# A change to a kernel

A Trainium2 kernel in raw Bass. Each change is traced through the code before it is run; then its result is given, and at the end why.

## The inputs

From the reference program:

~~~python
kernel_name = 'mk_seq_preln_d2_jaxref_r8_2044e9'
~~~

The reference program's inputs, by name, type and shape:

~~~text
L0_attn_hidden_states: float32 [8, 256, 128]
L0_attn_W_qkv: float32 [2048, 128]
L0_attn_conv_w: float32 [2048, 1, 4]
L0_attn_W_z: float32 [1024, 128]
L0_attn_W_b: float32 [16, 128]
L0_attn_W_a: float32 [16, 128]
L0_attn_dt_bias: float32 [16]
L0_attn_A_log: float32 [16]
L0_attn_norm_weight: float32 [64]
L0_attn_W_out: float32 [128, 1024]
L0_ffn_gate_w: float32 [8, 128]
L0_ffn_gate_b: float32 [8]
L0_ffn_w1: float32 [8, 128, 176]
L0_ffn_b1: float32 [8, 176]
L0_ffn_w3: float32 [8, 128, 176]
L0_ffn_b3: float32 [8, 176]
L0_ffn_w2: float32 [8, 176, 128]
L0_ffn_b2: float32 [8, 128]
L0_ffn_sw1: float32 [128, 176]
L0_ffn_sb1: float32 [176]
L0_ffn_sw3: float32 [128, 176]
L0_ffn_sb3: float32 [176]
L0_ffn_sw2: float32 [176, 128]
L0_ffn_sb2: float32 [128]
L1_attn_ln1_g: float32 [128]
L1_attn_ln1_b: float32 [128]
L1_attn_ln2_g: float32 [128]
L1_attn_ln2_b: float32 [128]
L1_attn_Wqkv: float32 [128, 384]
L1_attn_Wo: float32 [128, 128]
L1_attn_W1: float32 [128, 512]
L1_attn_b1: float32 [512]
L1_attn_W2: float32 [512, 128]
L1_attn_b2: float32 [128]
L1_ffn_shared_up: float32 [1, 128, 512]
L1_ffn_shared_down: float32 [1, 512, 128]
L1_ffn_routed_up: float32 [8, 128, 512]
L1_ffn_routed_down: float32 [8, 512, 128]
L1_ffn_router_w: float32 [128, 8]
~~~

## The kernel

This version passes the check below. Parts that the changes do not touch are left out, as marked.

~~~python
from contextlib import ExitStack
import numpy as np
import concourse.bass as bass
from concourse import mybir
F32 = mybir.dt.float32
BF16 = mybir.dt.bfloat16
ALU = mybir.AluOpType
ACT = mybir.ActivationFunctionType
X_AXIS = mybir.AxisListType.X
XY_AXIS = mybir.AxisListType.XY
P = 128
SEQS, SEQ = 8, 256
CH = SEQ // P
PAIRS, G = SEQS // 2, 2 * CH
KH, VH, DH = 8, 16, 64
QK_TILES, V_TILES = 4, 8
MIX = 2 * QK_TILES + V_TILES
NP = MIX // 2
TAPS = 4
BATCH = 4
NB = VH // BATCH
BLOCK = 32
QUADS = P // BLOCK
HEADS = CH * VH
# ... lines 25 to 55 left out
MERGE64 = (7, 5, 6, 7)
INV_STEPS = 2 * BLOCK - 2
PAIR_BANK = (0, 1, 3, 4, 2, 4, 2, 4)
KK_BANKS = ((3, 4), (5, 6))
# ... lines 60 to 65 stand in the diff
DOWN0 = (4, 0, 2, 4)
ARENA = 44032
AT_MIX, AT_REST = 11520, 13568
AT_PAIR = AT_MIX + UP0 * P
def constants():
# ... lines 71 to 76 left out
    theta = np.arange(SEQ, dtype=np.float32)[:, None] * inv_freq[None, :].astype(np.float32)
    cos, sin = np.repeat(np.cos(theta), 2, 1), np.repeat(np.sin(theta), 2, 1)
    sin[:, 0::2] *= -1
    for j in range(CH):
        for q, scale in enumerate((AD ** -0.5, 1.0)):
            at = (j * 2 + q) * AD
            c[:, C_COS + at:C_COS + at + AD] = cos[j * P:(j + 1) * P] * scale
            c[:, C_SIN + at:C_SIN + at + AD] = sin[j * P:(j + 1) * P] * scale
# ... lines 85 to 90 left out
        self.engine, self.sem, self.seq, self.per_seq, self.n = engine, sem, seq, per_seq, 0
# ... lines 92 to 97 left out
def program(nc, t, out):
    with ExitStack() as ctx:
# ... lines 100 to 110 left out
        conv_w = sb("conv_w", [P, MIX, TAPS])
# ... lines 112 to 137 left out
        def carve(phase, shape, at=None):
# ... lines 139 to 148 left out
        at = carve(1, [HEADS, P])
        atc = carve(1, [HEADS, BLOCK])
        inv = carve(1, [BLOCK, BLOCK])
        inv_tmp = carve(1, [256])
        tt = carve(1, [HEADS, 2 * BLOCK])
        xs32 = carve(1, [HEADS, BLOCK])
# ... lines 155 to 160 stand in the diff
        a_wqkv = carve(1, [3 * P], at=a_w)
        a_wo = carve(1, [P], at=a_w + 3 * P)
        a_w1 = carve(1, [HT1 * P], at=a_w + 4 * P)
        a_w2 = carve(1, [HT1, P], at=a_w + 8 * P)
        assert a_w + 12 * P <= AT_MIX
        w_mix = carve(1, [MIX * P])
        w1 = carve(1, [UP0 * P], at=AT_MIX)
        assert taken[1] == AT_REST
        w_z = carve(1, [VH * DH])
        mix_qk = [carve(1, [2 * QK_TILES, SEQ])]
        mix_v = carve(1, [V_TILES, SEQ])
        hT3 = carve(1, [3, SEQ])
        dm = [carve(1, [HEADS, P])]
        w_out = carve(1, [V_TILES, P])
        mix_qk.append(carve(1, [2 * QK_TILES, SEQ]))
        hz = carve(1, [3, VH, DH])
# ... lines 177 to 187 left out
        um = carve(1, [HEADS, P])
        k_tok = carve(1, [QK_TILES, P])
        v_tok = carve(1, [CH, VH, DH])
        eps = carve(1, [VH, DH])
        w_eps = carve(1, [VH, DH])
        state = carve(1, [QK_TILES, P])
        kstate = w_eps
        qstate = carve(1, [VH, DH])
# ... lines 196 to 198 left out
        o_rstd = sb("o_rstd", [P, VH])
# ... lines 200 to 240 left out
        ps = ctx.enter_context(nc.psum_tensor("ps", [P, 8, 512], F32))
        names = (
            "consts_in small_in w_a_in w_b_in w_c_in w_d_in m_down_in w2r_cleared setup_pool setup_dve setup_act "
            "alog_split "
# ... lines 245 to 251 stand in the diff
            "merged hn_ready ks_psum r_ready qs_psum qs_done hzT_psum hzT_ready y_psum "
            "pair_loaded ln_var ln_rstd norm_scaled h_ready hT_psum hT_ready "
            "lg_psum shift_ready rexp_done rw_ready rwT_psum rwT_ready "
# ... lines 255 to 261 left out
        def after(engine, name, count):
            if count > 0:
                engine.wait_ge(s[name], count)
        def stages(it):
            return 0 <= it < SEQS, 0 <= it + 1 < SEQS, 0 <= it + 2 < SEQS
        def squared(i):
            return dm[i % 2][:, 0:VH // 2, :].rearrange("p h (a d) -> p (h a) d", d=DH)
        def hz_slot(i, c):
            return hz[:, (CH * i + c) % 3, :, :]
# ... lines 271 to 276 left out
        def over_last(ap, n):
            return ap.unsqueeze(2).to_broadcast([ap.shape[0], ap.shape[1], n])
# ... lines 279 to 288 left out
        def conv_tile(f, m):
            return mix_qk[f % 2][:, m, :] if m < 2 * QK_TILES else mix_v[:, m - 2 * QK_TILES, :]
        @block.sync
        def _(sp):
# ... lines 293 to 299 left out
            for it in range(-2, SEQS):
# ... lines 301 to 316 left out
                if it + 1 == SEQS - 1:
                    sp.wait_ge(s["b64_psum"], 4 * SEQS)
                    sp.wait_ge(s["um_blocks"], QUADS * SEQS)
# ... lines 320 to 339 left out
        def _(pool):
# ... lines 341 to 349 left out
            pool.dma_start(w2r[DH:DH + H1R, 1:E:2, :], t["w2r"][DH:DH + H1R, 0:E // 2, :]).then_inc(s["w_b_in"], 16)
# ... lines 351 to 356 left out
            pool.memset(um[:, :, :], 0.0).then_inc(s["setup_pool"], 1)
# ... lines 358 to 360 left out
            pool.tensor_scalar(w_out[:, :, :], w_out[:, :, :], norm_w[:, 0:1], None, ALU.mult)\
# ... lines 362 to 367 left out
            def masked_decays(n, k):
                c, b = k // NB, k % NB
                if k == 0:
                    pool.wait_ge(s["logdec_ready"], n + 1)
                    after(pool, "uc_ready", n)
                if k == 2:
                    after(pool, "b32_psum", 2 * n)
                if k >= NB:
                    pool.wait_ge(s["sum_psum"], CH * NB * n + k - NB + 1)
                pool.tensor_tensor(gm[k % NB].rearrange("p (g a n) -> p g a n", g=2, a=2),
                                   upto.unsqueeze(1).unsqueeze(1).to_broadcast([P, 2, 2, P]),
                                   over_last3(batch_of(log_decay[n % 2][:, c, :], b), P), ALU.mult)\
                    .then_inc(s["gm_ready"], 1)
            def weighted(i, b):
                pool.wait_ge(s["e_ready"], 4 * i + b // 2 + 1)
# ... lines 383 to 391 stand in the diff
                pool.tensor_tensor(rstd[:, lo:hi], var_eps[:, lo:hi], half_power[:, lo:hi], ALU.pow)\
                    .then_inc(s["ln_rstd"], 1)
            for it in range(-2, SEQS):
                has_i, has_n, has_f = stages(it)
# ... lines 396 to 398 left out
                if has_n:
                    for k in range(5, CH * NB):
                        masked_decays(n, k)
                if has_i:
                    after(pool, "y_psum", CH * i)
                    for b in range(NB):
# ... lines 405 to 415 stand in the diff
                for k in range(1, 6):
                    inverse_root(it, k)
                pool.wait_ge(s["xp_ready"], it + 1)
                me.did(pool.tensor_tensor(x2[:, :, :], x2[:, :, :], xp[:, :, :], ALU.add))
                me.settle()
                pool.tensor_tensor(x2[:, :, :], x2[:, :, :], over_heads(a_b2[:, :], G), ALU.add)\
# ... lines 422 to 424 left out
                pool.tensor_tensor(x2[:, :, :], x2[:, :, :], h_tok[:, :, :], ALU.add).then_inc(s["h_pool"], 1)
# ... lines 426 to 433 left out
        def _(act):
            act.dma_start(conv_w[:, :, :], t["conv_w"]).then_inc(s["small_in"], 16)
            act.dma_start(dt_bias[:, :], t["dt_bias"].partition_broadcast(P)).then_inc(s["small_in"], 16)
            act.dma_start(a_log[:, :], t["A_log"].partition_broadcast(P)).then_inc(s["small_in"], 16)
            for j in range(2):
                act.dma_start(norm_w[DH * j:DH * (j + 1), :], t["norm_weight"].rearrange("(d a) -> d a", a=1))\
# ... lines 440 to 449 left out
            def turned_norm(f):
                act.wait_ge(s["d_hT_psum"], f + 1)
                after(act, "z_psum", 4 * (f - 2))
                act.activation(hT3[:, f % 3, :], ps[:, 2, 0:SEQ], ACT.Copy).then_inc(s["d_hT_ready"], 1)
            def exponentials(f):
                act.wait_ge(s["exp_in_ready"], f + 1)
                after(act, "logdec_ready", f)
                act.activation(exp_out[:, :, :], exp_in[:, :, :], ACT.Exp).then_inc(s["exp_done"], 1)
            def decay_matrix(n, k):
                c, b = k // NB, k % NB
                if b == 0:
                    after(act, "o_psum", 4 * (n - 2) + 2 * (c + 1))
                    after(act, "o_var", CH * (n - 1))
                act.wait_ge(s["sum_psum"], CH * NB * n + k + 1)
# ... lines 464 to 468 left out
            def chunk_ends(n):
                act.wait_ge(s["gam_psum"], n + 1)
                after(act, "qs_done", 2 * (n - 1))
                after(act, "we_ready", NB * (n - 1))
                act.activation(ends[n % 2][:, :, :], ps[:, 2, 0:2 * VH].rearrange("p (a h) -> p a h", a=2), ACT.Exp)\
                    .then_inc(s["gam_ready"], 1)
            def seed(f, p):
                act.wait_ge(s["mix_psum"], NP * f + p + 1)
                if p == 0:
                    after(act, "qs_psum", 2 * (f - 1))
                if p == QK_TILES:
                    after(act, "vtok_psum", 4 * f)
                for j in range(2):
# ... lines 482 to 487 stand in the diff
                    both = mix_qk[f % 2][:, 2 * p:2 * p + 2, :]
                else:
                    both = mix_v[:, 2 * p - 2 * QK_TILES:2 * p - 2 * QK_TILES + 2, :]
                act.activation(both, both, ACT.Silu).then_inc(s["qk_silu" if p < QK_TILES else "v_silu"], 1)
            def v_tokens(n, c, j):
                act.wait_ge(s["vtok_psum"], 4 * n + 2 * c + j + 1)
                after(act, "e_psum", 4 * (n - 1) + 2 * (c + 1))
                act.activation(v_tok[:, c, 8 * j:8 * (j + 1), :], ps[:, V_BANKS[j], :].rearrange("p (a b) -> p a b", b=DH),
                               ACT.Copy).then_inc(s["vtok_ready"], 1)
            def k_tokens(n):
                act.wait_ge(s["ktok_psum"], n + 1)
                after(act, "s_psum", n)
                act.activation(k_tok[:, :, :], ps[:, 2, :].rearrange("p (a b) -> p a b", b=P), ACT.Copy)\
                    .then_inc(s["ktok_ready"], 1)
            def diagonal_blocks(n, c):
                hs = slice(VH * c, VH * (c + 1))
                after(act, "b32_psum", 2 * n)
                after(act, "um_blocks", QUADS * n)
                for lo, hi in ((0, NB),) if c == 0 else ((0, NB - 1), (NB - 1, NB)):
                    act.wait_ge(s["at_ready"], CH * NB * n + NB * c + hi)
                    for q in range(QUADS):
                        r = slice(BLOCK * q, BLOCK * (q + 1))
                        act.activation(atc[r, hs, :].rearrange("p (g y) n -> p g y n", g=2)[:, :, 2 * lo:2 * hi, :],
                                       at[r, hs, r].rearrange("p (g y) n -> p g y n", g=2)[:, :, 2 * lo:2 * hi, :], ACT.Copy)\
                            .then_inc(s["atc_ready"], 1)
            def solved32(n, c):
                act.wait_ge(s["a32_psum"], 2 * n + c + 1)
                after(act, "b32_psum", 2 * n)
                act.wait_ge(s["sum_psum"], CH * NB * (n + 1))
                act.activation(xs32[:, VH * c:VH * (c + 1), :], ps[:, LEVEL32[c], :].rearrange("p (h d) -> p h d", d=BLOCK), ACT.Copy)\
                    .then_inc(s["x32_ready"], 1)
            def second_block(n):
# ... lines 520 to 530 stand in the diff
                after(act, "e_psum", 4 * n)
                src = ps[:, LEVEL32[c], :].rearrange("p (h d) -> p h d", d=BLOCK)
                act.wait_ge(s["t2_ready"], n + 1)
                act.activation(tt[32:64, hs, 0:32], src[32:64], ACT.Copy)
                act.activation(um[64:96, hs, 96:128], src[64:96], ACT.Copy, scale=-1.0)
                act.activation(um[0:32, hs, 32:64], src[0:32], ACT.Copy, scale=-1.0).then_inc(s["u32_ready"], 1)
            def solved64(n, c, g):
# ... lines 538 to 543 stand in the diff
                hs = slice(VH * c + 8 * g, VH * c + 8 * (g + 1))
                act.wait_ge(s["b64_psum"], 4 * n + 2 * c + g + 1)
                act.activation(um[0:64, hs, 64:128], ps[0:64, MERGE64[2 * c + g], :].rearrange("p (h d) -> p h d", d=DH), ACT.Copy)\
                    .then_inc(s["u64_ready"], 1)
            def solutions(i, c):
                if c == 0:
                    after(act, "o_psum", 4 * i)
                else:
                    act.wait_ge(s["o_psum"], 4 * i + 2)
                    act.wait_ge(s["we_ready"], NB * (i + 1))
                for g in range(2):
                    act.wait_ge(s["e_psum"], 4 * i + 2 * c + g + 1)
                    act.activation(eps[:, 8 * g:8 * (g + 1), :], ps[:, 5 + g, :].rearrange("p (a b) -> p a b", b=DH), ACT.Copy)\
                        .then_inc(s["e_ready"], 1)
            def gate(i, c, j):
                act.wait_ge(s["z_psum"], 4 * i + 2 * c + j + 1)
                after(act, "hzT_psum", 4 * (i - 1) + 2 * c)
                act.activation(hz_slot(i, c)[:, 8 * j:8 * (j + 1), :],
                               ps[:, (7, 5)[j], :].rearrange("p (a b) -> p a b", b=DH), ACT.Silu)\
                    .then_inc(s["z_done"], 1)
            def end_state(i):
                act.wait_ge(s["s_psum"], i + 1)
                after(act, "qs_psum", 2 * i)
                act.activation(state[:, :, :], ps[:, 6, :].rearrange("p (a b) -> p a b", b=P), ACT.Copy)\
                    .then_inc(s["s_ready"], 1)
            def squares(i, c):
                act.wait_ge(s["hz_ready"], 4 * i + 2 * (c + 1))
                after(act, "o_var", CH * i + c)
                act.activation(squared(i), hz_slot(i, c), ACT.Square).then_inc(s["hz_sq"], 1)
            def turned_heads(i, c, j):
# ... lines 574 to 578 left out
                act.activation(hzT[:, 4 * j:4 * (j + 1), :], ps[:, HT_BANKS[c], :].rearrange("p (a b) -> p a b", b=P),
                               ACT.Copy).then_inc(s["hzT_ready"], 1)
            def turned_first(i):
                act.wait_ge(s["hT_psum"], i * N_HT + 1)
                act.activation(hT0, ps[:, FIRST_TURN[i > 0], :], ACT.Copy).then_inc(s["hT_ready"], 1)
# ... lines 584 to 594 left out
            for it in range(-2, SEQS):
# ... lines 596 to 618 left out
                if has_n:
                    diagonal_blocks(n, 1)
                    for p in range(QK_TILES, NP):
# ... lines 622 to 642 left out
                if it == SEQS - 1:
                    hidden_tiles_of(0, 7)
                if has_n:
                    v_tokens(n, 1, 0)
# ... lines 647 to 656 stand in the diff
                    gate_of_tile(0, 8)
                if has_i:
                    turned_heads(i, 0, 1)
                    squares(i, 1)
# ... lines 661 to 665 left out
                if has_n:
                    for c in range(CH):
                        for j in range(2):
                            gate(n, c, j)
                    solved32(n, 0)
                    solved32(n, 1)
# ... lines 672 to 679 stand in the diff
                    turned_first(0)
                    act.wait_ge(s["w_b_in"], 16 * 10)
# ... lines 682 to 689 stand in the diff
                    gate_of_tile(0, 0)
                if has_f:
                    seed(f, 6)
                    silu(f, 0)
# ... lines 694 to 724 left out
            def pair_layers(it, more):
                def transpose_out(k, gb=None):
                    act.wait_ge(s["hT_psum"], it * N_HT + k + 1)
                    src = ps[:, 7, :]
                    if gb is None:
                        act.activation(hT_m, src, ACT.Copy).then_inc(s["hT_ready"], 1)
                    else:
                        act.activation(hT, src, ACT.Identity, bias=ln_gb[:, 2 * gb + 1:2 * gb + 2],
                                       scale=ln_gb[:, 2 * gb:2 * gb + 1]).then_inc(s["hT_ready"], 1)
# ... lines 734 to 785 left out
                act.activation(a_outT, ps[:, 4, :], ACT.Copy).then_inc(s["aoT_ready"], 1)
# ... lines 787 to 805 left out
        def _(pe):
# ... lines 807 to 826 left out
            def chunk_ends(n, f, has_f):
# ... lines 828 to 833 left out
                pe.matmul(ps[:, 2, VH:2 * VH], ident, log_beta[n % 2][:, 0, :], start=False, stop=True)\
                    .then_inc(s["gam_psum"], 1)
            def gate(i, n, c, j, has_i):
                if c == 1:
                    pe.wait_ge(s["z_done"], 4 * n + j + 1)
                elif has_i:
                    pe.wait_ge(s["hz_ready"], 4 * i + 3 + j)
                pe.matmul(ps[:, (7, 5)[j], :], hT3[:, n % 3, c * P:(c + 1) * P], w_z[:, 512 * j:512 * (j + 1)],
                          start=True, stop=True).then_inc(s["z_psum"], 1)
            def project(f, p, n, has_n):
                if p >= 5:
                    pe.wait_ge(s["conv_done"], NP * f + p - 1)
                elif not has_n:
                    pe.wait_ge(s["exp_in_ready"], f + 1)
                elif p < 2:
                    pe.wait_ge(s["dm_ready"], CH * NB * n + p + 7)
                elif p == 2:
                    pe.wait_ge(s["pt_ready"], CH * NB * (n + 1))
# ... lines 852 to 858 left out
            def decay_sums(n, k):
                if k < 2:
                    pe.wait_ge(s["conv_done"], NP * n + k + 1)
                else:
                    pe.wait_ge(s["dm_ready"], CH * NB * n + k - 1)
                pe.matmul(ps[:, k % 2, :].rearrange("p (h n) -> p h n", h=BATCH), causal_bf[:, 0, :],
                          over_heads(ident_bf[:, :], BATCH), start=True, stop=False, skip_group_check=True)
                pe.wait_ge(s["gm_ready"], CH * NB * n + k + 1)
                pe.matmul(ps[:, k % 2, :], beyond, gm[k % NB], start=False, stop=True, skip_group_check=True)\
                    .then_inc(s["sum_psum"], 1)
            def key_products(n, k):
                c, b = k // NB, k % NB
                cs = slice(c * P, (c + 1) * P)
                if k == 0:
                    pe.wait_ge(s["qk_silu"], QK_TILES * (n + 1))
                    pe.wait_ge(s["conv_done"], NP * (n + 1))
                elif k == 1:
                    after(pe, "u64_ready", 4 * n)
                else:
                    pe.wait_ge(s["pt_ready"], CH * NB * n + k - 1)
# ... lines 879 to 884 left out
            def v_tokens(n, f, c, j, has_f):
                if c == 0 and j == 0:
                    pe.wait_ge(s["v_silu"], (NP - QK_TILES) * (n + 1))
                    pe.wait_ge(s["gam_ready"], n + 1)
                    if has_f:
                        pe.wait_ge(s["exp_in_ready"], f + 1)
                elif c == 0:
                    pe.wait_ge(s["pt_ready"], CH * NB * (n + 1))
# ... lines 893 to 904 left out
            def solve32(i, n, c, has_i):
                if c == 0:
                    pe.wait_ge(s["tt_ready"], n + 1)
                pe.wait_ge(s["z_done"], 4 * n + 3 + c)
# ... lines 909 to 914 left out
            def merge32(n, c):
                if c == 0:
                    pe.wait_ge(s["uc_ready"], n + 1)
                pe.wait_ge(s["x32_ready"], 2 * n + c + 1)
                for h in range(VH):
                    v = VH * c + h
                    o = slice(BLOCK * h, BLOCK * (h + 1))
                    pe.matmul(ps[0:32, LEVEL32[c], o], xs32[32:64, v, :], uc[32:64, v, :], start=True, stop=True)
                    pe.matmul(ps[64:96, LEVEL32[c], o], xs32[96:128, v, :], uc[96:128, v, :], start=True, stop=True)
                    mm = pe.matmul(ps[32:64, LEVEL32[c], o], uc[32:64, v, :], xs32[32:64, v, :], start=True, stop=True)
                mm.then_inc(s["b32_psum"], 1)
            def solve_head64(n, c, g, h):
                v = VH * c + 8 * g + h
                return pe.matmul(ps[64:128, LEVEL64[2 * c + g], DH * h:DH * (h + 1)], at[0:64, v, 64:128], tt[0:64, v, :],
                                 start=True, stop=True)
            def merge_head64(n, c, g, h):
                v = VH * c + 8 * g + h
                return pe.matmul(ps[0:64, MERGE64[2 * c + g], DH * h:DH * (h + 1)], xs64[64:128, v, :], um[64:128, v, 64:128],
# ... lines 933 to 940 left out
            def solve_and_merge64(n, g):
                pe.wait_ge(s["u32_ready"], 2 * n + 2)
                pe.wait_ge(s["um_blocks"], QUADS * n + 2)
# ... lines 944 to 948 left out
                merging.then_inc(s["b64_psum"], 1)
            def merge64(n, g):
                pe.wait_ge(s["x64_ready"], 4 * n + 4)
                if g == 1:
                    pe.wait_ge(s["u64_ready"], 4 * n + 1)
                for h in range(8):
                    mm = merge_head64(n, 1, g, h)
                mm.then_inc(s["b64_psum"], 1)
# ... lines 957 to 962 stand in the diff
                if c == 1:
                    pe.wait_ge(s["r_ready"], 2 * (i + 1))
                    if g == 1:
                        pe.wait_ge(s["qs_done"], 2 * i + 1)
                for h in range(8):
                    v = 8 * g + h
                    mm = pe.matmul(ps[:, 5 + g, h * DH:(h + 1) * DH], um[:, VH * c + v, :], v_tok[:, c, v, :],
                                   start=True, stop=True)
                mm.then_inc(s["e_psum"], 1)
            def outputs(i, c, g):
                pe.wait_ge(s["e_ready"], 4 * i + 2 * c + g + 1)
                if c == 0 and g == 0:
                    after(pe, "x_updated", CH * i)
                if c == 1 and g == 0:
                    pe.wait_ge(s["qs_done"], 2 * i + 2)
                for h in range(8):
                    v = 8 * g + h
                    mm = pe.matmul(ps[:, (7, 5)[g], h * DH:(h + 1) * DH], dm[i % 2][:, VH * c + v, :], eps[:, v, :],
                                   start=True, stop=True)
                mm.then_inc(s["o_psum"], 1)
            def end_state(i):
                pe.wait_ge(s["ktok_ready"], i + 1)
                pe.wait_ge(s["we_ready"], NB * (i + 1))
                for m in range(QK_TILES):
                    for k in (m, m + QK_TILES):
                        r = DH * (k // QK_TILES)
                        mm = pe.matmul(ps[r:r + DH, 6, m * P:(m + 1) * P], k_tok[:, m, r:r + DH],
                                       w_eps[:, 2 * k:2 * k + 2, :].rearrange("p a b -> p (a b)"), start=True, stop=True)
                mm.then_inc(s["s_psum"], 1)
            def from_state(i, first, banks, frees, done):
                for free, count in frees:
                    pe.wait_ge(s[free], count)
                for m in range(QK_TILES):
                    for g in range(2):
                        r = DH * g
                        mm = pe.matmul(ps[:, banks[g], m * P:(m + 1) * P], mix_qk[i % 2][r:r + DH, first + m, P:2 * P],
                                       state[r:r + DH, m, :], start=True, stop=True)
                        if m == QK_TILES - 1:
                            mm.then_inc(s[done], 1)
            def turn_heads(i, c, j):
                if j == 0:
                    pe.wait_ge(s["hn_ready"], CH * i + c + 1)
# ... lines 1005 to 1028 left out
            def turn_first(i):
                pe.wait_ge(s["h_ready"], i * N_LN + 1)
                if i == 0:
                    pe.wait_ge(s["dm_ready"], CH * NB * SEQS)
# ... lines 1033 to 1056 left out
            for it in range(-2, SEQS):
# ... lines 1058 to 1156 left out
                if it == SEQS - 2:
# ... lines 1158 to 1160 left out
                    pe.wait_ge(s["pt_ready"], CH * NB * SEQS)
# ... lines 1162 to 1426 left out
        def _(dve):
# ... lines 1428 to 1438 left out
            def norm_before(me, src, chunks, prefix):
# ... lines 1440 to 1447 left out
                dve.tensor_scalar(var_eps[:, lo:hi], mv[:, lo:hi, 1], 1e-5, None, ALU.add).then_inc(s[prefix + "ln_var"], 1)
            def norm_after(me, src, dst, chunks, prefix, count):
                dve.wait_ge(s[prefix + "ln_rstd"], count)
                for c in range(*chunks):
                    ins = dve.tensor_scalar(dst[:, c, :], src[:, c, :], mv[:, c, 0:1], rstd[:, c:c + 1],
                                            ALU.subtract, ALU.mult)
# ... lines 1454 to 1456 left out
            def prepare(me, f, part):
                if part == 0:
                    dve.wait_ge(s["ln_loaded"], 16 * f + 16)
                    norm_before(me, x_ln, (0, CH), "d_")
                else:
                    after(dve, "d_hT_psum", f)
# ... lines 1463 to 1470 stand in the diff
                        ins = dve.scalar_tensor_tensor(
                            conv_tile(f, m)[:, sh:SEQ], ps[:, PAIR_BANK[p], j * SEQ:(j + 1) * SEQ - sh],
                            conv_w[:, m, TAPS - 1 - sh:TAPS - sh], conv_tile(f, m)[:, sh:SEQ], ALU.mult, ALU.add)
                        if sh < TAPS - 1:
                            me.did(ins)
                ins.then_inc(s["conv_done"], 1)
            def exponents(me, i):
                dve.wait_ge(s["ba_psum"], i + 1)
                after(dve, "exp_done", i)
                ba = ps[:, 2, BA_AT:BA_AT + CH * 2 * VH].rearrange("p (c n) -> p c n", c=CH)
                me.did(dve.tensor_scalar(pre[:, :, 0:VH], ba[:, :, 0:VH], -1.0, None, ALU.mult))
                me.did(dve.tensor_tensor(pre[:, :, VH:2 * VH], ba[:, :, VH:2 * VH], over_heads(dt_bias[:, :], CH), ALU.add))
                me.settle()
                dve.scalar_tensor_tensor(exp_in[:, :, :], pre[:, :, :], -1.0, pre[:, :, :], ALU.mult, ALU.min)\
                    .then_inc(s["exp_in_ready"], 1)
            def log_decays(me, i, part):
                u = exp_out[:, :, :]
                ld = log_decay[i % 2][:, :, :]
                if part == 0:
                    dve.wait_ge(s["exp_done"], i + 1)
                    me.did(dve.tensor_scalar(sp_s[:, :, :], u, 2.0, None, ALU.add))
# ... lines 1492 to 1494 left out
                if part == 1:
                    me.did(dve.tensor_tensor(sp_s[:, :, :], sp_s[:, :, :], u, ALU.mult))
                    me.settle()
                    me.did(dve.tensor_tensor(sp_z[:, :, :], sp_s[:, :, :], sp_s[:, :, :], ALU.mult))
                    me.settle()
                    me.did(dve.tensor_scalar(sp_p[:, :, :], sp_z[:, :, :], ATANH[0], None, ALU.mult))
                    for a in ATANH[1:]:
                        me.settle()
                        me.did(dve.scalar_tensor_tensor(sp_p[:, :, :], sp_p[:, :, :], a, sp_z[:, :, :], ALU.add, ALU.mult))
                if part == 2:
                    me.settle()
                    me.did(dve.scalar_tensor_tensor(sp_p[:, :, :], sp_p[:, :, :], 1.0, sp_s[:, :, :], ALU.add, ALU.mult))
                    me.did(dve.tensor_scalar(pre[:, :, :], pre[:, :, :], 0.0, None, ALU.max))
                    me.settle()
                    me.did(dve.scalar_tensor_tensor(sp_p[:, :, :], sp_p[:, :, :], 2.0, pre[:, :, :], ALU.mult, ALU.add))
                    me.settle()
                    after(dve, "gm_ready", CH * NB * (i - 1))
                    after(dve, "gam_psum", i - 1)
                    after(dve, "dm_ready", CH * NB * (i - 1))
                    me.did(dve.tensor_scalar(log_beta[i % 2][:, :, :], sp_p[:, :, 0:VH], -1.0, None, ALU.mult))
# ... lines 1515 to 1521 left out
            def products(me, n, k):
                c, b = k // NB, k % NB
                dve.wait_ge(s["kk_psum"], CH * NB * n + k + 1)
                dve.wait_ge(s["dm_ready"], CH * NB * n + k + 1)
                if k == 0:
                    after(dve, "a64_psum", 4 * n)
# ... lines 1528 to 1530 left out
                dve.tensor_tensor(batch_rows(at, c, b),
                                  qk[:, :, 1:2, :].to_broadcast([P, 2, 2, P]), d, ALU.mult).then_inc(s["at_ready"], 1)
                dve.tensor_tensor(d, qk[:, :, 0:1, :].to_broadcast([P, 2, 2, P]), d, ALU.mult).then_inc(s["pt_ready"], 1)
            def steps_of_inverse(me, n, first, last):
                if first == 0:
                    dve.wait_ge(s["atc_ready"], 3 * QUADS * (n + 1))
                    assert me.n == 0
                    me.did(dve.transpose(inv, atc[:, :, :].rearrange("p b i -> p i b")))
                for j in range(max(first, 1), last):
                    rows = BLOCK - 1 - j
                    tmp = inv_tmp[:, 0:rows * j].rearrange("p (i c) -> p i c", c=j)
                    me.settle()
                    me.did(dve.tensor_tensor(tmp, inv[:, j + 1:BLOCK, j:j + 1].to_broadcast([P, rows, j]),
                                             inv[:, j:j + 1, 0:j].to_broadcast([P, rows, j]), ALU.mult))
                    me.settle()
                    me.did(dve.tensor_tensor(inv[:, j + 1:BLOCK, 0:j], inv[:, j + 1:BLOCK, 0:j], tmp, ALU.subtract))
            def turned_inverse(me, n):
                me.did(dve.memset(inv.rearrange("p i j -> p (i j)")[:, 0:BLOCK * BLOCK:BLOCK + 1], -1.0))
                me.settle()
                assert me.n == INV_STEPS, me.n
                dve.transpose(tt[:, :, 0:BLOCK].rearrange("p b j -> p j b"), inv.rearrange("p i j -> p j i"))\
                    .then_inc(s["tt_ready"], 1)
                dve.transpose(uc.rearrange("p b i -> p i b"), inv).then_inc(s["uc_ready"], 1)
            def g16(i, hs):
                return over_last(ends[i % 2][:, 0, hs], DH)
            def halves(bank):
                return ps[:, bank, :].rearrange("p (h d) -> p h d", d=DH)
            def gated(me, i, c, g):
                hs = slice(8 * g, 8 * (g + 1))
                if g == 0:
                    dve.wait_ge(s["z_done"], 4 * i + 2 * (c + 1))
                dve.wait_ge(s["o_psum"], 4 * i + 2 * c + g + 1)
                o = halves((7, 5)[g])
                if c == 1:
                    me.did(dve.tensor_tensor(qstate[:, hs, :], o, qstate[:, hs, :], ALU.add))
                    me.settle()
                    o = qstate[:, hs, :]
                dve.scalar_tensor_tensor(hz_slot(i, c)[:, hs, :], o, DH ** -0.5, hz_slot(i, c)[:, hs, :], ALU.mult, ALU.mult)\
# ... lines 1569 to 1581 stand in the diff
                    dve.wait_ge(s["x_loaded"], 16 * i + 16)
                dve.wait_ge(s["y_psum"], CH * i + c + 1)
                dve.tensor_tensor(x_res[:, c, :], ps[:, 6 + c, 0:P], x_in[:, c, :], ALU.add)\
                    .then_inc(s["x_updated"], 1)
            def take_state(me, i):
                for g in range(2):
                    hs = slice(8 * g, 8 * (g + 1))
                    dve.wait_ge(s["ks_psum"], 2 * i + g + 1)
                    if g == 0:
                        dve.wait_ge(s["gam_ready"], i + 1)
                    me.did(dve.tensor_tensor(kstate[:, hs, :], halves((7, 5)[g]), g16(i, hs), ALU.mult))
# ... lines 1593 to 1595 left out
            def query_state(me, i):
                for g in range(2):
                    hs = slice(8 * g, 8 * (g + 1))
                    dve.wait_ge(s["qs_psum"], 2 * i + g + 1)
                    dve.tensor_tensor(qstate[:, hs, :], halves((6, 7)[g]), g16(i, hs), ALU.mult)\
# ... lines 1601 to 1607 left out
            def route(me, it, k, with_bias):
# ... lines 1609 to 1612 left out
                dve.tensor_tensor(logit[:, :, :], lg, over_last(rmax[:, :], E), ALU.subtract)\
                    .then_inc(s["shift_ready"], 1)
                dve.wait_ge(s["rexp_done"], it * N_RT + k + 1)
                me.did(dve.tensor_reduce(rsum[:, :], rexp[:, :, :], X_AXIS, ALU.add))
# ... lines 1617 to 1619 left out
                me.did(dve.tensor_tensor(score[:, :, :], rexp[:, :, :], over_last(rsum[:, :], E), ALU.mult))
                me.settle()
                chosen = score
                if with_bias:
                    me.did(dve.tensor_tensor(biased[:, :, :], score[:, :, :], over_heads(gate_b[:, :], G), ALU.add))
# ... lines 1625 to 1647 left out
                dve.tensor_tensor(chosen_weights, score[:, :, :], is2[:, :, :], ALU.mult).then_inc(s["rw_ready"], 1)
# ... lines 1649 to 1656 left out
            for it in range(-2, SEQS):
# ... lines 1658 to 1706 left out
                    product_of_tile(0, 7)
                if has_i:
                    sum_squares(me, i, 0)
                if it == SEQS - 1:
# ... lines 1711 to 1718 stand in the diff
                    gated(me, i, 1, 0)
                    gated(me, i, 1, 1)
                if it == SEQS - 1:
                    product_of_tile(0, 8)
# ... lines 1723 to 1726 left out
                if has_n:
                    steps_of_inverse(lanes, n, 27, BLOCK - 1)
# ... lines 1729 to 1733 left out
                if it == SEQS - 1:
                    product_of_tile(0, 10)
                    product_of_tile(0, 11)
# ... lines 1737 to 1744 stand in the diff
                    dve.wait_ge(s["w_b_in"], 16 * 10)
                    for k in range(4):
                        product_of_tile(0, k)
# ... lines 1748 to 1755 left out
            def pair_layers(it, more):
                me = me2
                def accumulate(p, e, bank):
                    q = EXPERTS * p + e
                    dve.wait_ge(s["mdown_psum"], q + 1)
                    after(dve, "mdown_used", q)
                    if e == 0:
                        after(dve, "x_stored", 16 * p)
                        dve.tensor_tensor(x_m[:, :, :], ps[:, bank, :].rearrange("p (c d) -> p c d", c=G), x2[:, :, :], ALU.add)\
                            .then_inc(s["mdown_used"], 1)
                        return
                    for c in range(G):
                        ins = dve.scalar_tensor_tensor(x_m[:, c, :], ps[:, bank, c * P:(c + 1) * P],
                                                       gates[:, c, e - 1:e], x_m[:, c, :], ALU.mult, ALU.add)
# ... lines 1770 to 1782 left out
                after(dve, "mdown_used", EXPERTS * (it - 1) + 1)
                for half in range(2):
                    chunks = range(CH * half, CH * (half + 1))
                    for c in chunks:
                        dve.wait_ge(s["down_psum"], it * G + c + 1)
                        me.did(dve.tensor_tensor(x2[:, c, :], pair_in[:, c, :], ps[:, 7 - c % 2, 0:P], ALU.add))
# ... lines 1789 to 1934 left out
~~~

## The check

Each version is built for the chip and then run in the instruction-level simulator with its race detector on. The run must end, and the outputs must be finite and agree with the reference within bounds. A version can fail by a data race, a semaphore race, a deadlock, NaN or inf, wrong values, a read of memory that it has not written, or a refusal by the build. The simulator fills memory that was never written with NaN and refuses most reads of bytes that still belong to an earlier tile. The race detector takes semaphore waits and drains, with what follows from them, as order. Queue order serves between TensorE's matmuls and transposes, except in the row-tile case below; on another engine it does not order a compute instruction's write after an earlier compute instruction's read, whatever the distance. It also counts as data races, when nothing orders them, two engines on one PSUM bank and 32-partition quadrant, reads included; two matmuls from different row tiles of one tiling mode into one bank and quadrant; and two Pool instructions in which different Q7 cores both read or both write the same 16 partitions, the cores being counted from each operand's start partition. A wait on an engine's compute instruction covers its earlier compute instructions. Most reads of SBUF or PSUM bytes last written under another tensor's name are refused, padding included.

## Change 1, to the kernel above

~~~diff
--- before.py
+++ after.py
@@ -60,6 +60,7 @@
 HT_BANKS = (6, 7)
 V_BANKS = (2, 4)
 BA_AT = 256
+TAPPED = 5
 FIRST_TURN, FIRST_LOGITS = (0, 7), (2, 6)
 UP_ORDER = (*range(E, E + 4), *range(E), E + 4, E + 5)
 AHEAD = 1
@@ -155,6 +156,7 @@
         xs64 = carve(1, [HEADS, DH])
         assert taken[1] == AT_MIX
         uc = atc
+        tap = [xs64[:, 8 * r:8 * (r + 1), :].rearrange("p (j b) d -> p j (b d)", j=2) for r in range(2)]
         m_up = carve(1, [E + 1, HT1 * P], at=0)
         m_down = carve(1, [E + 1, HT1, P], at=(E + 1) * HT1 * P)
         a_w = 2 * (E + 1) * HT1 * P
@@ -245,7 +247,7 @@
             "act_step dve_step first_step inv_step dve_step2 pool_step2 "
             "x_loaded ln_loaded x_updated x1_stored d_ln_var d_ln_rstd d_h_ready d_hT_psum d_hT_ready "
             "ba_psum exp_in_ready exp_done logdec_ready mix_psum seeded "
-            "conv_done qk_silu v_silu z_psum z_done gam_psum gam_ready "
+            "tapped tap_added conv_done qk_silu v_silu z_psum z_done gam_psum gam_ready "
             "ktok_psum ktok_ready vtok_psum vtok_ready gm_ready sum_psum dm_ready kk_psum at_ready pt_ready "
             "w1_in atc_ready t2_ready tt_ready uc_ready um_blocks a32_psum x32_ready b32_psum u32_ready a64_psum x64_ready "
             "b64_psum u64_ready e_psum e_ready we_ready s_psum s_ready o_psum hz_ready hz_sq o_var o_rstd_ready "
@@ -383,9 +385,24 @@
                 hs = slice(BATCH * b, BATCH * (b + 1))
                 pool.tensor_tensor(w_eps[:, hs, :], eps[:, hs, :], over_last(ends[i % 2][:, 1, hs], DH), ALU.mult)\
                     .then_inc(s["we_ready"], 1)
+            def add_tap(f, p):
+                pool.wait_ge(s["seeded"], f * MIX + 2 * p + 2)
+                pool.wait_ge(s["tapped"], 2 * (TAPPED * f + p + 1))
+                both = mix_qk[f % 2][:, 2 * p:2 * p + 2, 1:SEQ] if p < QK_TILES else mix_v[:, 0:2, 1:SEQ]
+                pool.tensor_tensor(both, both, tap[p % 2][:, :, 1:SEQ], ALU.add).then_inc(s["tap_added"], 1)
             def root_of_squares(i, c):
                 pool.wait_ge(s["o_var"], CH * i + c + 1)
+                after(pool, "hn_ready", CH * i + c)
                 pool.tensor_tensor(o_rstd[:, :], ssq[:, :], half_power[:, 0:VH], ALU.pow).then_inc(s["o_rstd_ready"], 1)
+            def normalise(i, c):
+                pool.wait_ge(s["o_rstd_ready"], CH * i + c + 1)
+                pool.tensor_tensor(hz_slot(i, c), hz_slot(i, c), over_last(o_rstd[:, :], DH), ALU.mult)\
+                    .then_inc(s["hn_ready"], 1)
+            def unit_blocks(n, q):
+                pool.wait_ge(s["uc_ready"], n + 1)
+                after(pool, "e_psum", 4 * n)
+                r = slice(BLOCK * q, BLOCK * (q + 1))
+                pool.tensor_scalar(um[r, :, r], uc[r, :, :], -1.0, None, ALU.mult).then_inc(s["um_blocks"], 1)
             def inverse_root(i, k):
                 lo, hi = NORMS[k]
                 pool.wait_ge(s["ln_var"], i * N_LN + k + 1)
@@ -405,11 +422,36 @@
                         weighted(i, b)
                 if has_i:
                     root_of_squares(i, 0)
+                    normalise(i, 0)
+                if has_f:
+                    for p in range(TAPPED):
+                        add_tap(f, p)
+                if has_i:
                     root_of_squares(i, 1)
+                    normalise(i, 1)
+                if has_n:
+                    pool.wait_ge(s["gm_ready"], CH * NB * (n + 1))
+                    after(pool, "hn_ready", CH * (i + 1))
+                    if has_f:
+                        pool.wait_ge(s["tap_added"], TAPPED * (f + 1))
+                    unit_blocks(n, 2)
+                    pool.wait_ge(s["um_blocks"], QUADS * n + 1)
+                    unit_blocks(n, 3)
+                    pool.wait_ge(s["um_blocks"], QUADS * n + 2)
                 if it == SEQS - 2:
                     inverse_root(0, 0)
-                if has_f:
-                    for k in range(NB + 1):
+                    pool.wait_ge(s["ln_rstd"], 1)
+                if has_f:
+                    masked_decays(f, 0)
+                    masked_decays(f, 1)
+                    pool.wait_ge(s["gm_ready"], CH * NB * f + 2)
+                if has_n:
+                    unit_blocks(n, 0)
+                    pool.wait_ge(s["um_blocks"], QUADS * n + 3)
+                    unit_blocks(n, 1)
+                    pool.wait_ge(s["um_blocks"], QUADS * n + 4)
+                if has_f:
+                    for k in range(2, NB + 1):
                         masked_decays(f, k)
             me = Steps(pool, s["pool_step2"], 0, 0)
             def pair_layers(it, more):
@@ -482,6 +524,13 @@
                     m = 2 * p + j
                     act.activation(conv_tile(f, m), ps[:, PAIR_BANK[p], j * SEQ:(j + 1) * SEQ], ACT.Copy,
                                    scale=conv_w[:, m, TAPS - 1:TAPS]).then_inc(s["seeded"], 1)
+            def second_tap(f, p):
+                after(act, "tap_added", TAPPED * f + p - 1)
+                after(act, "b64_psum", 4 * (f - 1))
+                for j in range(2):
+                    m = 2 * p + j
+                    act.activation(tap[p % 2][:, j, 1:SEQ], ps[:, PAIR_BANK[p], j * SEQ:(j + 1) * SEQ - 1], ACT.Copy,
+                                   scale=conv_w[:, m, TAPS - 2:TAPS - 1]).then_inc(s["tapped"], 1)
             def silu(f, p):
                 act.wait_ge(s["conv_done"], NP * f + p + 1)
                 if p < QK_TILES:
@@ -520,11 +569,6 @@
                 act.wait_ge(s["tt_ready"], n + 1)
                 act.activation(tt[BLOCK:2 * BLOCK, :, BLOCK:2 * BLOCK], tt[BLOCK:2 * BLOCK, :, 0:BLOCK], ACT.Copy)\
                     .then_inc(s["t2_ready"], 1)
-            def unit_blocks(n, q):
-                act.wait_ge(s["uc_ready"], n + 1)
-                after(act, "e_psum", 4 * n)
-                r = slice(BLOCK * q, BLOCK * (q + 1))
-                act.activation(um[r, :, r], uc[r, :, :], ACT.Copy, scale=-1.0).then_inc(s["um_blocks"], 1)
             def merged32(n, c):
                 hs = slice(VH * c, VH * (c + 1))
                 act.wait_ge(s["b32_psum"], 2 * n + c + 1)
@@ -538,6 +582,8 @@
                 hs = slice(VH * c + 8 * g, VH * c + 8 * (g + 1))
                 act.wait_ge(s["a64_psum"], 4 * n + 2 * c + g + 1)
                 after(act, "b64_psum", 4 * n)
+                if c == 0 and g == 0 and n + 1 < SEQS:
+                    act.wait_ge(s["tap_added"], TAPPED * (n + 2))
                 act.activation(xs64[64:128, hs, :], ps[64:128, LEVEL64[2 * c + g], :].rearrange("p (h d) -> p h d", d=DH), ACT.Copy)\
                     .then_inc(s["x64_ready"], 1)
             def merged64(n, c, g):
@@ -647,10 +693,15 @@
                     v_tokens(n, 1, 1)
                 if has_f:
                     seed(f, 0)
+                    second_tap(f, 0)
                     seed(f, 1)
+                    second_tap(f, 1)
                     seed(f, 2)
+                    second_tap(f, 2)
                     seed(f, 3)
+                    second_tap(f, 3)
                     seed(f, 4)
+                    second_tap(f, 4)
                 if has_i:
                     turned_heads(i, 0, 0)
                 if it == SEQS - 1:
@@ -672,8 +723,6 @@
                     second_block(n)
                     merged32(n, 0)
                     merged32(n, 1)
-                    unit_blocks(n, 2)
-                    unit_blocks(n, 3)
                     solved64(n, 0, 0)
                     solved64(n, 0, 1)
                 if it == SEQS - 2:
@@ -682,8 +731,6 @@
                 if has_f:
                     seed(f, 5)
                 if has_n:
-                    unit_blocks(n, 0)
-                    unit_blocks(n, 1)
                     solved64(n, 1, 0)
                     merged64(n, 0, 0)
                 if it == SEQS - 2:
@@ -957,6 +1004,7 @@
             def solve(i, c, g):
                 if c == 0 and g == 0:
                     pe.wait_ge(s["u64_ready"], 4 * (i + 1))
+                    pe.wait_ge(s["um_blocks"], QUADS * (i + 1))
                     pe.wait_ge(s["vtok_ready"], 4 * (i + 1))
                     if i + 1 < SEQS:
                         pe.wait_ge(s["pt_ready"], CH * NB * (i + 2))
@@ -1463,8 +1511,11 @@
                     norm_after(me, x_ln, h_tok, (0, CH), "d_", f + 1)
             def convolve(me, f, p):
                 dve.wait_ge(s["seeded"], f * MIX + 2 * p + 2)
-                for sh in range(1, TAPS):
-                    if sh > 1:
+                first = 2 if p < TAPPED else 1
+                if p < TAPPED:
+                    dve.wait_ge(s["tap_added"], TAPPED * f + p + 1)
+                for sh in range(first, TAPS):
+                    if sh > first:
                         me.settle()
                     for j in range(2):
                         m = 2 * p + j
@@ -1569,13 +1620,10 @@
                     .then_inc(s["hz_ready"], 1)
             def sum_squares(me, i, c):
                 dve.wait_ge(s["hz_sq"], CH * i + c + 1)
+                after(dve, "o_rstd_ready", CH * i + c)
                 me.did(dve.tensor_reduce(ssq[:, :], squared(i), X_AXIS, ALU.add))
                 me.settle()
                 dve.tensor_scalar(ssq[:, :], ssq[:, :], 1.0 / DH, 1e-6, ALU.mult, ALU.add).then_inc(s["o_var"], 1)
-            def normalise(i, c):
-                dve.wait_ge(s["o_rstd_ready"], CH * i + c + 1)
-                dve.tensor_tensor(hz_slot(i, c), hz_slot(i, c), over_last(o_rstd[:, :], DH), ALU.mult)\
-                    .then_inc(s["hn_ready"], 1)
             def residual(i, c):
                 if c == 0:
                     after(dve, "x1_stored", 16 * i)
@@ -1711,8 +1759,6 @@
                     route(me, 0, 0, True)
                 if has_n:
                     steps_of_inverse(lanes, n, 13, 18)
-                if has_i:
-                    normalise(i, 0)
                 if has_n:
                     steps_of_inverse(lanes, n, 18, 22)
                 if has_i:
@@ -1737,8 +1783,6 @@
                 if has_f:
                     convolve(me, f, 0)
                     convolve(me, f, 1)
-                if has_i:
-                    normalise(i, 1)
                 if it == SEQS - 2:
                     first_norm(me, 0, 0)
                     first_norm(me, 0, 1)
~~~

### Trace

1. The diff in order.
- `TAPPED = 5`.
- `tap`: two views over `xs64` heads 0-7 and 8-15, each `[P, 2, 256]`.
- Semaphores `tapped` and `tap_added`.
- Pool gains `add_tap`, `normalise` (from DVE), `unit_blocks` (from ACT), and an `hn_ready` wait in `root_of_squares`.
- The Pool loop is reordered with self waits.
- ACT gains `second_tap` and a `tap_added` wait in `solved64`, and loses `unit_blocks`.
- PE `solve` waits on `um_blocks`.
- DVE `convolve` starts at shift 2 for pairs 0-4; `sum_squares` waits on `o_rstd_ready`; `normalise` leaves.

2. Shapes. `xs64[:, 8r:8r+8, :]` holds 8*64 = 512 elements, so `(j b) d` with j=2 gives 256 = SEQ columns. ACT writes columns 1:256 from PSUM columns 0:255 of each half, and Pool reads only 1:SEQ, so column 0, never written here, is never read. Pair 4 is m=8,9, which `conv_tile` maps to `mix_v` 0 and 1; `add_tap` uses `mix_v[:, 0:2, 1:SEQ]`. All Pool operands are in SBUF, as the Trainium skill's PSUM page requires of GpSimd.

3. Counts. `seeded` rises by 16 per f; after pair p it is 16f+2p+2, which is awaited. `tapped` is 2(5f+p+1) after both halves. `convolve(f,p)` waits `tap_added` at 5f+p+1. Each semaphore has one incrementing engine in queue sequence, so a different increment cannot meet these waits.

4. Can ACT overwrite a tap slot Pool still reads? Inside one f, `second_tap(f,2)` waits 5f+1, which is `add_tap(f,0)`, and pair 4 waits 5f+3, which is `add_tap(f,2)`. Across f the parity breaks: pair 4 of f-1 used slot 0, and `second_tap(f,0)` waits only for 5f-1. For f>=2, ACT already passed `solved64(f-2,0,0)`, whose wait is `TAPPED * (n + 2)` = 5f. For f=1 there is no earlier `solved64`. There `seed(1,0)` waits `mix_psum` 9; `project(1,0)` waits `dm_ready` 7; `decay_matrix` k=6 waits `sum_psum` 7; PE waits `gm_ready` 7. Pool issues that decay in the next trip, after `add_tap(0,4)`, and a wait on an engine's compute instruction covers its earlier compute instructions. Slot 0 is ordered; slot 1 needs only 5f-1 at most.

5. `xs64` against taps. `second_tap(f,...)` waits `b64_psum` 4(f-1), so merges of n=f-2 have read `xs64`. `solved64(n,0,0)` then waits 5(n+2), all taps of f=n+1; heads 8-15 follow on ACT behind that wait. For n=7 there is no f and the wait is skipped. The name is the carved one, and SP's reload waits `b64_psum` 32.

6. PSUM banks. `second_tap` reads `PAIR_BANK[p]` on ACT, and DVE reads it only after `tap_added`, which follows `tapped`. `project(f,5)` reuses bank 4 after `conv_done` 8f+4, that is pair 3. No overlap results.

7. DVE steps. `convolve` drops 10 `me.did` calls per f. Would a fixed per-sequence base mismatch? The body of `Steps` and the creation of the main `me` are left out. The same `me` serves f and i work whose presence changes by trip, so a fixed base looks unlikely, but this is not shown. With first=2, shift 2 reads what Pool finished and shift 3 settles.

8. `normalise` on Pool. It waits its own `o_rstd_ready`; that followed `o_var`, which followed ACT's `hz_sq`, so the in-place write comes after ACT's read. The next `root_of_squares` waits `hn_ready` 2i+c before rewriting `o_rstd`, and `sum_squares` waits `o_rstd_ready` 2i+c before rewriting `ssq`.

9. Q7 cores. `unit_blocks(n,2)` starts at partition 64, so core 0 handles partitions core 4 handled in full-width instructions. Before it come waits on `gm_ready`, `hn_ready` and `tap_added`. At it=-1 the last earlier instruction is `add_tap(1,4)`, covered by `tap_added` 10. At it=3 it is `normalise(3,1)`, covered by `hn_ready` 8. At it=6, also `normalise`. Each block is followed by an `um_blocks` wait, 4n+1 to 4n+4; `ln_rstd` 1 and `gm_ready` 8f+2 cover what sits between. The setup memset of `um` lies behind the same waits.

10. `um` and `uc`. Solves of the previous sequence are covered by `e_psum` 4n. Merges read blocks 2 and 3 after `um_blocks` 4n+2. `solve` reads everything and now waits 4(i+1), replacing ACT order lost by the move. `diagonal_blocks` waits `um_blocks` 4n before rewriting `atc`, the storage of `uc`.

11. Cycles on a middle trip. ACT stops at `second_tap(f,2)` for `add_tap(f,0)`, which is behind `normalise(i,0)`. That needs `squares(i,0)`; its call is left out, but `turned_heads(i,0,0)` sits directly behind the seeds and needs that result, so it must lie earlier. `add_tap(f,4)` needs only ACT. `normalise(i,1)` needs `squares(i,1)`, which stands on ACT before `solved32`. Then `unit_blocks(n,2)` needs `uc_ready`, which involves no `um_blocks` of this n.

12. Trip it=6. Pool now does `inverse_root(0,0)` before blocks 0 and 1 of n=7, while SP waits `um_blocks` 32. Would the pair load sit behind that wait? Formerly ACT issued `turned_first(0)`, which needs that first norm, ahead of `unit_blocks(n,0)`. The norm therefore already did not depend on blocks 0 and 1, so no cycle closes.

13. Values. The second tap is rounded in the arena type before being added; the order of terms is unchanged, so the difference is small.

14. Weighing. No printed line fails. The riskiest access is `second_tap(f,0)` into slot 0 with its wait one short; `act.wait_ge(s["tap_added"], TAPPED * (n + 2))` and, for f=1, the `gm_ready` chain close it. What remains is the unseen step base and hidden queue positions. The forecast is a pass.

Verdict before the run: it passes the check (chance of passing: 82 in 100).

### Result

The version passed the check. It also gave the right result on a Trainium2 chip.

## Why change 1 passed

A near version failed with a data race:

~~~text
RaceCondition: Serialization hazard (Pool instruction with Q7 core 4 reading SBUF partitions 64-79 then Pool instruction with Q7 core 0 reading SBUF partitions 64-79): the earlier instruction is Pool instruction #45 and engine Pool is only synchronized with Pool instructions through #43 when the current instruction issues; two Q7 cores both reading, or both writing, the same 16 SBUF partitions at the same time can corrupt data and hang the Pool engine (seen on trn2 hardware). Make the Pool engine wait for the earlier instruction's completion before it issues the current one.
Earlier instruction:
[cut]
~~~

From that version to this one:

~~~diff
--- before.py
+++ after.py
@@ -433,4 +433,6 @@
                     pool.wait_ge(s["gm_ready"], CH * NB * (n + 1))
                     after(pool, "hn_ready", CH * (i + 1))
+                    if has_f:
+                        pool.wait_ge(s["tap_added"], TAPPED * (f + 1))
                     unit_blocks(n, 2)
                     pool.wait_ge(s["um_blocks"], QUADS * n + 1)
~~~

The tightest place is the switch on Pool from full-width work to `unit_blocks(n, 2)`, whose operands start at partition 64. The cores are counted from the operand's start, so core 0 takes partitions 64-79, which core 4 took in `add_tap`.

On trip it=-1 (f=1, n=0) the last Pool work before it is `add_tap(1, 4)`. `after(pool, "hn_ready", CH * (i + 1))` has count 0 there and waits for nothing. `gm_ready` 8 covers only decays and other compute instructions issued earlier. Through ACT, `tapped` for pair 4 implies `after(act, "tap_added", TAPPED * f + p - 1)` = 8, which is `add_tap(1, 2)`. Pairs 3 and 4 stay uncovered.

That matches the near version's message: #45 is the earlier instruction, and Pool is synchronized only through #43. So #43 is likely `add_tap(1, 2)`, #45 `add_tap(1, 4)`, and the current instruction `unit_blocks(0, 2)`.

The line `pool.wait_ge(s["tap_added"], TAPPED * (f + 1))`, here 10, closes it. On trips with an i, `normalise(i, 1)` comes after the taps, and `hn_ready` 2(i+1) covers it. The `um_blocks` waits after each block separate the blocks from one another and from later work. The rule on two Q7 cores comes from the check's description and the message.

The trace in hindsight. The forecast was right. Step 9 decided it: it took it=-1 and named `add_tap(1,4)` as covered by `tap_added` 10, the wait that the near version lacked. It did not note that `hn_ready` has count 0 there. Step 7 left the fixed base of `Steps` open because its body is left out; the pass settles that the 10 dropped `me.did` calls per f break nothing in this check. Step 11 placed `squares(i,0)` by inference, since its call is left out; the finished run fits that. Step 13 took the arena type without a printed dtype, and the agreement within bounds covers it.

To carry over. When Pool work with a nonzero start partition is placed after full-width Pool work, check on every trip, the first ones above all where an `after` count is 0, that Pool waits on the completion of the last instruction before it.
